# A change to a kernel

A Trainium2 kernel in raw Bass. Each change is traced through the code before it is run; then its result is given, and at the end why.

## The inputs

From the reference program:

~~~python
kernel_name = 'mk_flamingo_gated_d1_seqx_r4_6d3a7f'
~~~

The reference program's inputs, by name, type and shape:

~~~text
x: float32 [16, 128, 256]
ctx_1024: float32 [16, 128, 256]
g_xattn: float32 [1]
g_ffn: float32 [1]
L0_xattn_Wq: float32 [256, 256]
L0_xattn_Wk: float32 [256, 256]
L0_xattn_Wv: float32 [256, 256]
L0_xattn_Wo: float32 [256, 256]
L0_ffn_w1: float32 [1024, 256]
L0_ffn_conv_w: float32 [1024, 1, 3]
L0_ffn_conv_b: float32 [1024]
L0_ffn_w2: float32 [256, 1024]
~~~

## The kernel

This version passes the check below. Parts that the changes do not touch are left out, as marked.

~~~python
from contextlib import ExitStack
import concourse.bass as bass
from concourse import mybir
F32 = mybir.dt.float32
F32R = mybir.dt.float32r
BF16 = mybir.dt.bfloat16
ALU = mybir.AluOpType
ACT = mybir.ActivationFunctionType
AX = mybir.AxisListType
P = 128
NB = 16
D = 256
KD = D // P
NH = 16
DH = D // NH
HID = 1024
NC_ = HID // P
NG = 4
GH = NH // NG
ROW = P // NG
VW = DH + 1
AVW = P
PARTS = 3
SB = 4
GT = SB * P
NGRP = NB // SB
EPS_LN = 1e-5
EPS_Q = 1e-5
QMAX = 127.0
TILES = (3, 3, 2, 0)
ROUND = 12582912.0
def wait(eng, sem, value):
    if isinstance(value, int) and value <= 0:
        return
    eng.wait_ge(sem, value)
def apart(eng, passed):
    eng.sem_inc(passed, 1)
def build(nc, x, ctxT, wqT, wkT, wvT, woT, w1T, w2T, cwb, gates, out):
    with ExitStack() as stack:
        def sb(name, shape, dt=F32):
            return stack.enter_context(nc.sbuf_tensor(name, shape, dt))
        def ps(name, cols):
            return stack.enter_context(nc.psum_tensor(name, [P, cols], F32))
        def sem(name):
            return stack.enter_context(nc.semaphore(name))
        ident = sb("ident", [P, P])
        ident16 = sb("ident16", [P, P], BF16)
        ones = sb("ones", [P, P])
# ... lines 49 to 54 left out
        wq = sb("wq", [P, KD * D])
        wk = sb("wk", [P, KD * D])
        wv = sb("wv", [P, KD * D])
        wo = sb("wo", [P, KD * D])
        w1f = sb("w1f", [P, KD * HID])
        w2f = sb("w2f", [P, NC_ * D])
        w1q = sb("w1q", [P, KD * HID], BF16)
        w2q = sb("w2q", [P, NC_ * D], BF16)
        conv = sb("conv", [P, 4 * NC_])
        gate_row = sb("gate_row", [1, 2])
        gate = sb("gate", [P, 2])
        abs_sum = sb("abs_sum", [P, 2])
        w_mean = sb("w_mean", [P, 2])
        w_scale = sb("w_scale", [P, 2])
        w_deq = sb("w_deq", [P, 2])
# ... lines 70 to 78 left out
        QT = [sb(f"QT{i}", [P, KD * P]) for i in range(2)]
        KT = [sb(f"KT{i}", [P, KD * 2 * P]) for i in range(2)]
        QTr = sb("QTr", [P, KD * P], F32R)
        KTr = sb("KTr", [P, KD * 2 * P], F32R)
        V = [sb(f"V{i}", [P, (NH - 1) * VW + AVW]) for i in range(2)]
# ... lines 84 to 100 left out
        y = sb("y", [P, NGRP * NC_ * GT])
        z = [sb(f"z{i}", [P, HID]) for i in range(2)]
        zmax = [sb(f"zmax{i}", [P, 4]) for i in range(2)]
        zdeq = [sb(f"zdeq{i}", [P, 1]) for i in range(2)]
        zq = [sb(f"zq{i}", [P, HID]) for i in range(2)]
        zqT = [sb(f"zqT{i}", [P, HID], BF16) for i in range(2)]
        ps_max2 = ps("ps_max2", 1024)
# ... lines 108 to 110 left out
        ps_av = ps("ps_av", 512)
        ps_out = ps("ps_out", 512)
# ... lines 113 to 116 left out
        ps_xqT = ps_out[:, 0:PARTS * KD * P // 2].bitcast(BF16)
        ps_setup = ps_proj[:, 0:4]
        ps_z, ps_zq = ps_score, ps_proj
        ps_f = [ps_av[:, 0:D], ps_out[:, 0:D]]
        ps_zl = [ps_score, ps_max2]
        ident_zero, ident_done, ident16_done, const_done = (
            sem("ident_zero"), sem("ident_done"), sem("ident16_done"), sem("const_done"))
# ... lines 124 to 127 left out
        wk_in, wv_in, wq_in, wo_in = sem("wk_in"), sem("wv_in"), sem("wq_in"), sem("wo_in")
        small_in, gate_in, xres_in, w1_in, w2_in = (
            sem("small_in"), sem("gate_in"), sem("xres_in"), sem("w1_in"), sem("w2_in"))
        abs_done, sums_ready, gate_ready, gate_done = (
            sem("abs_done"), sem("sums_ready"), sem("gate_ready"), sem("gate_done"))
        mean_done, scale_done, deq_done, wq1_step, wq2_step = (
            sem("mean_done"), sem("scale_done"), sem("deq_done"), sem("wq1_step"), sem("wq2_step"))
        st1_done, mv1_done, var1_done, rstd1_done, xn_done = (
            sem("st1_done"), sem("mv1_done"), sem("var1_done"), sem("rstd1_done"), sem("xn_done"))
        xT_ready, xT_done, kv_ready, k_done, v_done, q_ready, q_done = (
            sem("xT_ready"), sem("xT_done"), sem("kv_ready"), sem("k_done"), sem("v_done"), sem("q_ready"), sem("q_done"))
        kr_done, qr_done, max_ready, max_done, neg_hi, neg_done, mT_ready, mT_done = (
            sem("kr_done"), sem("qr_done"), sem("max_ready"), sem("max_done"), sem("neg_hi"),
            sem("neg_done"), sem("mT_ready"), sem("mT_done"))
# ... lines 142 to 147 left out
        hi_done, rest_step, parts_done, xq_ready, xq_done = (
            sem("hi_done"), sem("rest_step"), sem("parts_done"), sem("xq_ready"), sem("xq_done"))
        h_ready, tap1_done, tap0_done, conv_done, z_done = (
            sem("h_ready"), sem("tap1_done"), sem("tap0_done"), sem("conv_done"), sem("z_done"))
        zT_ready, zmax_step, zs_done, zdeq_done, zq_done, zqT_ready, zqT_done, f_ready, res_done = (
            sem("zT_ready"), sem("zmax_step"), sem("zs_done"), sem("zdeq_done"), sem("zq_done"),
            sem("zqT_ready"), sem("zqT_done"), sem("f_ready"), sem("res_done"))
        w1q_done, w2q_done = sem("w1q_done"), sem("w2q_done")
        gp_passed, dve_passed, act_passed = sem("gp_passed"), sem("dve_passed"), sem("act_passed")
        stored, const_ones, mask_done, rest_mid = (
            sem("stored"), sem("const_ones"), sem("mask_done"), sem("rest_mid"))
# ... lines 159 to 162 left out
        def _(sp):
            def load_x(b, p):
                wait(sp, xn_done, b - 1)
                sp.dma_start(xin[p][:, :], x[bass.ds(b * P, P), :]).then_inc(x_in[p], 16)
            def load_c(b, p):
                wait(sp, kv_ready, b - 1)
                sp.dma_start(cin[p][:, :], ctxT[bass.ds(b * P, P), :]).then_inc(c_in[p], 16)
            load_x(0, 0)
            load_c(0, 0)
            tiled = "(k p) n -> p k n"
            sp.dma_start(wk[:, :].rearrange("p (k n) -> p k n", k=KD), wkT.rearrange(tiled, p=P)).then_inc(wk_in, 16)
            sp.dma_start(wv[:, :].rearrange("p (k n) -> p k n", k=KD), wvT.rearrange(tiled, p=P)).then_inc(wv_in, 16)
            sp.dma_start(wq[:, :].rearrange("p (k n) -> p k n", k=KD), wqT.rearrange(tiled, p=P)).then_inc(wq_in, 16)
            load_x(1, 1)
            load_c(1, 1)
            sp.dma_start(conv[:, :], cwb).then_inc(small_in, 16)
            sp.dma_start(gate_row[:, :], gates).then_inc(gate_in, 16)
            sp.dma_start(wo[:, :].rearrange("p (k n) -> p k n", k=KD), woT.rearrange(tiled, p=P)).then_inc(wo_in, 16)
            sp.dma_start(xres[:, :].rearrange("p (b n) -> p b n", b=NB),
                         x.rearrange("(b p) n -> p b n", p=P)).then_inc(xres_in, 16)
            sp.dma_start(w1f[:, :].rearrange("p (k n) -> p k n", k=KD), w1T.rearrange(tiled, p=P)).then_inc(w1_in, 16)
            sp.dma_start(w2f[:, :].rearrange("p (k n) -> p k n", k=NC_), w2T.rearrange(tiled, p=P)).then_inc(w2_in, 16)
            with sp.Fori(2, NB - 1, 2) as i:
                for p in range(2):
                    load_x(i + p, p)
                    load_c(i + p, p)
            with sp.Fori(0, NB) as v:
                sp.wait_ge(res_done, v + 1)
                sp.dma_start(out[bass.ds(v * P, P), :], xres[:, bass.ds(v * D, D)]).then_inc(stored, 16)
            sp.wait_ge(stored, 16 * NB)
        @block.gpsimd
        def _(gp):
            gp.memset(ident[:, :], 0.0).then_inc(ident_zero, 1)
            gp.memset(minus_half[:, :], -0.5).then_inc(const_done, 1)
            gp.memset(minus_round[:, :], -ROUND).then_inc(const_done, 1)
            gp.memset(plus_round[:, :], ROUND).then_inc(const_done, 1)
            gp.wait_ge(ident_zero, 1)
            gp.affine_select(out=ident[:, :], in_=ident[:, :], compare_op=ALU.not_equal, fill=1.0, base=0,
# ... lines 201 to 208 left out
            def inv_std1(b):
                inv_std(b, mv1, var1, rstd1, mv1_done, var1_done, rstd1_done)
            def inv_std2(b):
                inv_std(b, mv2, var2, rstd2, mv2_done, var2_done, rstd2_done)
# ... lines 213 to 220 left out
            def split(b):
                hi, mid, lo = (xpart[:, i * D:(i + 1) * D] for i in range(PARTS))
                gp.wait_ge(hi_done, b + 1)
                gp.tensor_tensor(xrest[:, :], xdq[:, :], hi, ALU.subtract).then_inc(rest_step, 1)
                gp.wait_ge(rest_step, b + 1)
                apart(gp, gp_passed)
                gp.tensor_copy(mid, xrest[:, :]).then_inc(rest_mid, 1)
                gp.wait_ge(rest_mid, b + 1)
                gp.tensor_tensor(lo, xrest[:, :], mid, ALU.subtract).then_inc(parts_done, 1)
            def step(b, p, a=True, ln=True, c=True, d=True):
                if ln:
                    inv_std1(b + 2)
                if a:
                    round_qk(b + 1, 1 - p)
                if d:
                    split(b - 2)
                if c:
                    inv_std2(b - 1)
            inv_std1(0)
            inv_std1(1)
            round_qk(0, 0)
            step(0, 0, c=False, d=False)
            step(1, 1, d=False)
            step(2, 0)
# ... lines 245 to 254 left out
        def _(pe):
            def x_transpose(b, p):
                pe.wait_ge(xn_done, b + 1)
                wait(pe, q_done, b)
                for t in range(KD):
                    mm = pe.transpose(ps_xT[:, t * P:(t + 1) * P], xn[p][:, t * P:(t + 1) * P], ident[:, :])
                mm.then_inc(xT_ready, 1)
            def project_k(b, p):
                pe.wait_ge(c_in[p], loads(b, p))
                wait(pe, v_done, b)
                for t in range(KD):
                    for k in range(KD):
                        pe.matmul(ps_k[:, t * P:(t + 1) * P], wk[:, k * D + t * P:k * D + (t + 1) * P],
                                  cin[p][:, k * P:(k + 1) * P], start=(k == 0), stop=(k == KD - 1))
            def project_v(b, p):
                for k in range(KD):
                    mm = pe.matmul(ps_v, cin[p][:, k * P:(k + 1) * P], wv[:, k * D:(k + 1) * D],
                                   start=(k == 0), stop=(k == KD - 1))
                mm.then_inc(kv_ready, 1)
            def project_q(b):
                pe.wait_ge(xT_done, b + 1)
                for t in range(KD):
                    for k in range(KD):
                        mm = pe.matmul(ps_q[:, t * P:(t + 1) * P], wq[:, k * D + t * P:k * D + (t + 1) * P],
                                       xnT[:, k * P:(k + 1) * P], start=(k == 0), stop=(k == KD - 1))
                mm.then_inc(q_ready, 1)
            def row_scores(b, g):
                pe.wait_ge(kr_done, b + 1)
                pe.wait_ge(qr_done, b + 1)
                wait(pe, max_done, NG * b + g - 1)
                rows = slice(g * ROW, (g + 1) * ROW)
                for t in range(KD):
                    mm = pe.matmul(ps_max[g % 2][:, t * 2 * P:(t + 1) * 2 * P], QTr[rows, t * P:(t + 1) * P],
                                   KTr[rows, t * 2 * P:(t + 1) * 2 * P], start=True, stop=True)
                mm.then_inc(max_ready, 1)
            def max_transpose(b):
                pe.wait_ge(neg_done, b + 1)
                wait(pe, exp_done, NG * b - 1)
                pe.transpose(ps_maxT, negmax[:, :], ident16[:, :]).then_inc(mT_ready, 1)
# ... lines 294 to 316 left out
            def att_transpose(b):
                pe.wait_ge(att_done, b + 1)
                wait(pe, xq_done, b - 1)
                for t in range(KD):
                    mm = pe.transpose(ps_aT[:, t * P:(t + 1) * P], att[:, t * P:(t + 1) * P], ident[:, :])
                mm.then_inc(aT_ready, 1)
            def project_out(b):
                pe.wait_ge(aT_done, b + 1)
                for t in range(KD):
                    mm = pe.matmul(ps_o, attT[:, t * P:(t + 1) * P], wo[:, t * D:(t + 1) * D],
                                   start=(t == 0), stop=(t == KD - 1))
                mm.then_inc(o_ready, 1)
            def part_transpose(b):
                pe.wait_ge(parts_done, b + 1)
                pe.wait_ge(x1_done, min(b + 2, NB) if isinstance(b, int) else b + 2)
                for i in range(PARTS * KD):
                    mm = pe.transpose(ps_xqT[:, i * P:(i + 1) * P], xpart[:, i * P:(i + 1) * P], ident16[:, :])
                mm.then_inc(xq_ready, 1)
            def step(b, p, a=True, c=True, d=True, extra=lambda k: None):
                n, np_ = b + 1, 1 - p
                if a:
                    x_transpose(n, np_)
                    project_k(n, np_)
                max_transpose(b)
                if a:
                    project_v(n, np_)
                    project_q(n)
                extra(0)
# ... lines 345 to 367 left out
                if a:
                    row_scores(n, 3)
            def hidden(G, c):
                wait(pe, conv_done, NC_ * G + c - 1)
                for i in range(PARTS):
                    for k in range(KD):
                        mm = pe.matmul(ps_max[c % 2], w1q[:, k * HID + c * P:k * HID + (c + 1) * P],
                                       xqT[:, bass.ds((i * KD + k) * NB * P + G * GT, GT)],
                                       start=(i == 0 and k == 0), stop=(i == PARTS - 1 and k == KD - 1))
                mm.then_inc(h_ready, 1)
            def first_tiles(k):
                if k == 0:
                    pe.wait_ge(w1q_done, 1)
                for c in (2 * k, 2 * k + 1):
                    hidden(0, c)
            pe.wait_ge(ident_done, 1)
            x_transpose(0, 0)
            pe.wait_ge(wk_in, 16)
            project_k(0, 0)
            pe.wait_ge(wv_in, 16)
            project_v(0, 0)
            pe.wait_ge(wq_in, 16)
            project_q(0)
            for g in range(NG):
                row_scores(0, g)
            pe.wait_ge(gate_in, 16)
            pe.wait_ge(const_ones, 1)
            pe.wait_ge(v_done, 1)
            pe.matmul(ps_setup[:, 0:2], ones[0:1, :], gate_row[:, :], start=True, stop=True).then_inc(gate_ready, 1)
            pe.wait_ge(ident16_done, 1)
            pe.wait_ge(pick_w_done, 1)
            pe.wait_ge(v_ones, 2)
            pe.wait_ge(gate_done, 1)
            step(0, 0, c=False, d=False)
            pe.wait_ge(wo_in, 16)
            step(1, 1, d=False)
            pe.wait_ge(abs_done, 1)
            pe.wait_ge(v_done, 3)
            pe.matmul(ps_setup[:, 2:4], ones[:, :], abs_sum[:, :], start=True, stop=True).then_inc(sums_ready, 1)
            pe.wait_ge(mean_done, 1)
            step(2, 0)
            step(3, 1)
            with pe.Fori(4, NB - 3, 2) as i:
                step(i, 0)
                step(i + 1, 1)
            step(NB - 2, 0)
            step(NB - 1, 1, a=False, extra=first_tiles)
            att_transpose(NB - 1)
            project_out(NB - 1)
            part_transpose(NB - 2)
            part_transpose(NB - 1)
            def z_transpose(G, j, bank):
                pe.wait_ge(z_done, SB * G + j + 1)
                for c in range(NC_):
                    mm = pe.transpose(bank[:, c * P:(c + 1) * P], z[j % 2][:, c * P:(c + 1) * P], ident[:, :])
                mm.then_inc(zT_ready, 1)
            def zq_transpose(G, j):
                pe.wait_ge(zq_done, SB * G + j + 1)
                for c in range(NC_):
                    mm = pe.transpose(ps_zq[:, c * P:(c + 1) * P], zq[j % 2][:, c * P:(c + 1) * P], ident[:, :])
                mm.then_inc(zqT_ready, 1)
            def project_down(G, j):
                pe.wait_ge(zqT_done, SB * G + j + 1)
                for c in range(NC_):
                    mm = pe.matmul(ps_f[j % 2], zqT[j % 2][:, c * P:(c + 1) * P], w2q[:, c * D:(c + 1) * D],
                                   start=(c == 0), stop=(c == NC_ - 1))
                mm.then_inc(f_ready, 1)
            pe.wait_ge(xq_done, NB)
            pe.wait_ge(w2q_done, 1)
            with pe.Fori(0, NGRP - 1) as G:
                tile = 0
                for j in range(SB):
                    z_transpose(G, j, ps_z)
                    for c in range(tile, tile + TILES[j]):
                        hidden(G + 1, c)
                    tile += TILES[j]
                    zq_transpose(G, j)
                    project_down(G, j)
            last = NGRP - 1
            z_transpose(last, 0, ps_zl[0])
            for j in range(SB):
                if j + 1 < SB:
                    z_transpose(last, j + 1, ps_zl[(j + 1) % 2])
                zq_transpose(last, j)
                project_down(last, j)
        @block.scalar
        def _(act):
            def x_copy(b):
                act.wait_ge(xT_ready, b + 1)
                act.activation(xnT[:, :], ps_xT, ACT.Copy).then_inc(xT_done, 1)
            def kv_copy(b, p):
                act.wait_ge(kv_ready, b + 1)
                wait(act, score_ready, NG * (b - 1))
                wait(act, kr_done, b - 1)
                for e in range(2):
                    ac = act.activation(KT[p][:, :].rearrange("p (t e k) -> p t e k", t=KD, e=2)[:, :, e, :],
                                        ps_k.rearrange("p (t k) -> p t k", t=KD), ACT.Copy,
                                        scale=head_mask[:, e:e + 1])
                ac.then_inc(k_done, 1)
                wait(act, av_ready, NG * (b - 1))
                act.activation(V[p][:, 0:NH * VW].rearrange("p (h w) -> p h w", w=VW)[:, :, 0:DH],
                               ps_v.rearrange("p (h w) -> p h w", w=DH), ACT.Copy).then_inc(v_done, 1)
            def q_copy(b, p):
                act.wait_ge(q_ready, b + 1)
                wait(act, qr_done, b - 1)
                act.activation(QT[p][:, :], ps_q, ACT.Copy).then_inc(q_done, 1)
            def max_copy(b, p):
                act.wait_ge(mT_ready, b + 1)
                act.activation(maxT[p][:, :], ps_maxT, ACT.Copy).then_inc(mT_done, 1)
            def exponent(b, g):
                act.wait_ge(score_ready, NG * b + g + 1)
                wait(act, av_ready, NG * (b - 1) + g + 1)
                act.activation(prob[g][:, :], ps_score[:, (g % 2) * 512:(g % 2 + 1) * 512], ACT.Exp,
                               scale=DH ** -0.5).then_inc(exp_done, 1)
            def att_copy(b):
                act.wait_ge(aT_ready, b + 1)
                wait(act, o_ready, b)
                act.activation(attT[:, :], ps_aT, ACT.Copy).then_inc(aT_done, 1)
            def step(b, p, a=True, c=True, extra=lambda k: None):
                n, np_ = b + 1, 1 - p
                if a:
                    x_copy(n)
                max_copy(b, p)
                if a:
                    kv_copy(n, np_)
                    q_copy(n, np_)
                extra(0)
                exponent(b, 0)
                if c:
                    att_copy(b - 1)
                exponent(b, 1)
                extra(1)
                exponent(b, 2)
                extra(2)
                exponent(b, 3)
                extra(3)
            def middle_tap(H, c):
                act.wait_ge(h_ready, NC_ * H + c + 1)
                apart(act, act_passed)
                act.activation(y[:, bass.ds((H * NC_ + c) * GT, GT)], ps_max[c % 2], ACT.Identity,
                               bias=conv[:, 4 * c + 3:4 * c + 4],
                               scale=conv[:, 4 * c + 1:4 * c + 2]).then_inc(tap1_done, 1)
            def first_tiles(k):
                for c in (2 * k, 2 * k + 1):
                    middle_tap(0, c)
            x_copy(0)
            act.wait_ge(mask_done, 1)
            act.wait_ge(v_ones, 2)
            kv_copy(0, 0)
            q_copy(0, 0)
            act.wait_ge(gate_ready, 1)
            act.activation(gate[:, :], ps_setup[:, 0:2], ACT.Tanh).then_inc(gate_done, 1)
            step(0, 0, c=False)
            act.wait_ge(w1_in, 16)
            act.activation(y[:, 0:KD * HID], w1f[:, :], ACT.Abs, accum_out=abs_sum[:, 0:1])
            act.wait_ge(w2_in, 16)
            act.activation(y[:, KD * HID:2 * KD * HID], w2f[:, :], ACT.Abs,
                           accum_out=abs_sum[:, 1:2]).then_inc(abs_done, 1)
            step(1, 1)
            step(2, 0)
            step(3, 1)
            with act.Fori(4, NB - 3, 2) as i:
                step(i, 0)
                step(i + 1, 1)
            step(NB - 2, 0)
            act.wait_ge(small_in, 16)
            step(NB - 1, 1, a=False, extra=first_tiles)
            att_copy(NB - 1)
            def silu(G, j):
                act.wait_ge(conv_done, NC_ * (G + 1))
                apart(act, act_passed)
                act.activation(z[j % 2][:, :].rearrange("p (c n) -> p c n", n=P),
                               y[:, bass.ds(G * NC_ * GT, NC_ * GT)].rearrange("p (c s n) -> p s c n", c=NC_, n=P)[:, j],
                               ACT.Silu).then_inc(z_done, 1)
            def quantise(G, j, bank):
                act.wait_ge(zs_done, SB * G + j + 1)
                act.activation(zq[j % 2][:, :], bank[:, :], ACT.Identity, bias=plus_round[:, :],
                               scale=zmax[j % 2][:, 2:3]).then_inc(zq_done, 1)
            def quantised_copy(G, j):
                act.wait_ge(zqT_ready, SB * G + j + 1)
                act.activation(zqT[j % 2][:, :], ps_zq[:, :], ACT.Identity,
                               bias=minus_round[:, :]).then_inc(zqT_done, 1)
            act.wait_ge(const_done, 3)
            silu(0, 0)
            with act.Fori(0, NGRP - 1) as G:
                tile = 0
                for j in range(SB):
                    for c in range(tile, tile + TILES[j]):
                        middle_tap(G + 1, c)
                        if c == tile:
                            quantise(G, j, ps_z)
                    if not TILES[j]:
                        quantise(G, j, ps_z)
                    tile += TILES[j]
                    silu(G + (j + 1) // SB, (j + 1) % SB)
                    quantised_copy(G, j)
            last = NGRP - 1
            for j in range(SB):
                if j + 1 < SB:
                    silu(last, j + 1)
                quantise(last, j, ps_zl[j % 2])
                quantised_copy(last, j)
        @block.vector
        def _(dve):
            def at(b):
                return xres[:, bass.ds(b * D, D)]
            def norm_stats1(b, p):
                dve.wait_ge(x_in[p], loads(b, p))
                dve.bn_stats(stats1[:, :], xin[p][:, :]).then_inc(st1_done, 1)
                dve.wait_ge(st1_done, b + 1)
                apart(dve, dve_passed)
                dve.bn_aggr(mv1[:, :], stats1[:, :]).then_inc(mv1_done, 1)
            def norm1(b, p):
                dve.wait_ge(rstd1_done, b + 1)
                wait(dve, xT_ready, b - 1)
                dve.tensor_scalar(xn[p][:, :], xin[p][:, :], mv1[:, 0:1], rstd1[:, :],
                                  ALU.subtract, ALU.mult).then_inc(xn_done, 1)
            def row_max(b, g):
                dve.wait_ge(max_ready, NG * b + g + 1)
                dve.tensor_reduce(smax[:, g * GH:(g + 1) * GH],
                                  ps_max[g % 2].rearrange("p (j k) -> p j k", j=GH),
                                  AX.X, ALU.max).then_inc(max_done, 1)
# ... lines 590 to 606 left out
            def residual1(b):
                dve.wait_ge(o_ready, b + 1)
                dve.scalar_tensor_tensor(at(b), ps_o, gate[:, 0:1], at(b), ALU.mult, ALU.add).then_inc(x1_done, 1)
                dve.wait_ge(x1_done, b + 1)
                apart(dve, dve_passed)
                dve.bn_stats(stats2[:, :], at(b)).then_inc(st2_done, 1)
                dve.wait_ge(st2_done, b + 1)
                apart(dve, dve_passed)
                dve.bn_aggr(mv2[:, :], stats2[:, :]).then_inc(mv2_done, 1)
# ... lines 616 to 638 left out
            def part_copy(b):
                dve.wait_ge(xq_ready, b + 1)
                dve.tensor_copy(xqT[:, :].rearrange("p (i n) -> p i n", n=NB * P)[:, :, bass.ds(b * P, P)],
                                ps_xqT.rearrange("p (i n) -> p i n", n=P)).then_inc(xq_done, 1)
            def step(b, p, a=True, ln=True, c=True, d=True, extra=lambda k: None):
                n = b + 1
                if ln:
                    norm_stats1(b + 2, p)
                if d:
                    quantise1(b - 2)
                if ln:
                    norm1(b + 2, p)
                extra(0)
                if a:
                    row_max(n, 0)
                if c:
                    residual1(b - 1)
                extra(1)
                if a:
                    row_max(n, 1)
                extra(2)
                if d:
                    part_copy(b - 2)
                if a:
                    row_max(n, 2)
                extra(3)
                if a:
                    row_max(n, 3)
                    negate_max(n)
                normalise(b)
            def outer_taps(H, c):
                h3 = ps_max[c % 2].rearrange("p (s n) -> p s n", n=P)
                y3 = y[:, bass.ds((H * NC_ + c) * GT, GT)].rearrange("p (s n) -> p s n", n=P)
                dve.wait_ge(tap1_done, NC_ * H + c + 1)
                dve.scalar_tensor_tensor(y3[:, :, 1:P], h3[:, :, 0:P - 1], conv[:, 4 * c:4 * c + 1], y3[:, :, 1:P],
                                         ALU.mult, ALU.add).then_inc(tap0_done, 1)
                dve.wait_ge(tap0_done, NC_ * H + c + 1)
                dve.scalar_tensor_tensor(y3[:, :, 0:P - 1], h3[:, :, 1:P], conv[:, 4 * c + 2:4 * c + 3],
                                         y3[:, :, 0:P - 1], ALU.mult, ALU.add).then_inc(conv_done, 1)
            def first_tiles(k):
                for c in (2 * k, 2 * k + 1):
                    outer_taps(0, c)
            def ternary(wf, wt, i, step_done, done):
                dve.wait_ge(scale_done, 1)
                dve.tensor_scalar(wf[:, :], wf[:, :], w_scale[:, i:i + 1], 1.0, ALU.mult, ALU.min).then_inc(step_done, 1)
                dve.wait_ge(step_done, 1)
                dve.tensor_scalar(wf[:, :], wf[:, :], -1.0, ROUND, ALU.max, ALU.add).then_inc(step_done, 1)
                dve.wait_ge(step_done, 2)
                dve.tensor_scalar(wt[:, :], wf[:, :], ROUND, None, ALU.subtract).then_inc(done, 1)
            norm_stats1(0, 0)
            norm1(0, 0)
            norm_stats1(1, 1)
            norm1(1, 1)
            dve.memset(ones[:, :], 1.0).then_inc(const_ones, 1)
            dve.memset(negmax[:, :], 0.0).then_inc(negmax_zero, 1)
            for i in range(2):
                dve.memset(V[i][:, NH * VW:], 0.0)
                dve.memset(V[i][:, 0:NH * VW].rearrange("p (h w) -> p h w", w=VW)[:, :, DH:VW], 1.0).then_inc(v_ones, 1)
            dve.wait_ge(ident_done, 1)
            dve.tensor_copy(ident16[:, :], ident[:, :]).then_inc(ident16_done, 1)
            dve.tensor_reduce(head_mask[:, :], ident[:, :].rearrange("p (g e d) -> p e g d", e=2, d=DH),
                              AX.XY, ALU.add).then_inc(mask_done, 1)
            dve.tensor_reduce(pick[:, :], ident[:, :].rearrange("p (g q s j) -> p q j g s", q=4, s=2, j=GH)[:, 0],
                              AX.XY, ALU.add).then_inc(pick_done, 1)
            dve.wait_ge(pick_done, 1)
            dve.wait_ge(const_ones, 1)
            for j in range(GH):
                ins = dve.tensor_scalar(pick_w[:, j * P:(j + 1) * P], ones[:, :], pick[:, j:j + 1], None, ALU.mult)
            ins.then_inc(pick_w_done, 1)
            for g in range(NG):
                row_max(0, g)
            dve.wait_ge(negmax_zero, 1)
            negate_max(0)
            dve.wait_ge(gate_done, 1)
            step(0, 0, c=False, d=False)
            dve.wait_ge(xres_in, 16)
            step(1, 1, d=False)
            dve.wait_ge(sums_ready, 1)
            dve.tensor_scalar(w_mean[:, :], ps_setup[:, 2:4], 1.0 / (HID * D), EPS_Q,
                              ALU.mult, ALU.max).then_inc(mean_done, 1)
            dve.wait_ge(mean_done, 1)
            dve.reciprocal(w_scale[:, :], w_mean[:, :]).then_inc(scale_done, 1)
            dve.tensor_scalar(w_deq[:, 0:1], w_mean[:, 1:2], gate[:, 1:2], 1.0 / QMAX,
                              ALU.mult, ALU.mult).then_inc(deq_done, 1)
            step(2, 0)
            ternary(w1f, w1q, 0, wq1_step, w1q_done)
            step(3, 1)
            ternary(w2f, w2q, 1, wq2_step, w2q_done)
            with dve.Fori(4, NB - 3, 2) as i:
                step(i, 0)
                step(i + 1, 1)
            step(NB - 2, 0, ln=False)
            dve.wait_ge(small_in, 16)
            step(NB - 1, 1, a=False, ln=False, extra=first_tiles)
            quantise1(NB - 2)
            residual1(NB - 1)
            part_copy(NB - 2)
            quantise1(NB - 1)
            part_copy(NB - 1)
            def token_scale(G, j, bank):
                v = SB * G + j
                dve.wait_ge(zT_ready, v + 1)
                dve.tensor_reduce(zmax[j % 2][:, 0:1], bank[:, :], AX.X, ALU.max,
                                  apply_absolute_value=True).then_inc(zmax_step, 1)
                dve.wait_ge(zmax_step, 3 * v + 1)
                dve.tensor_scalar(zmax[j % 2][:, 1:2], zmax[j % 2][:, 0:1], EPS_Q, None, ALU.max).then_inc(zmax_step, 1)
                dve.wait_ge(zmax_step, 3 * v + 2)
                dve.reciprocal(zmax[j % 2][:, 3:4], zmax[j % 2][:, 1:2]).then_inc(zmax_step, 1)
                dve.tensor_scalar(zdeq[j % 2][:, :], zmax[j % 2][:, 1:2], w_deq[:, 0:1], None, ALU.mult).then_inc(zdeq_done, 1)
                dve.wait_ge(zmax_step, 3 * v + 3)
                dve.tensor_scalar(zmax[j % 2][:, 2:3], zmax[j % 2][:, 3:4], QMAX, None, ALU.mult).then_inc(zs_done, 1)
            def residual2(G, j):
                v = SB * G + j
                dve.wait_ge(f_ready, v + 1)
                dve.wait_ge(zdeq_done, v + 1)
                dve.scalar_tensor_tensor(at(v), ps_f[j % 2], zdeq[j % 2][:, :], at(v),
                                         ALU.mult, ALU.add).then_inc(res_done, 1)
            dve.wait_ge(deq_done, 1)
            with dve.Fori(0, NGRP - 1) as G:
                tile = 0
                for j in range(SB):
                    token_scale(G, j, ps_z)
                    for c in range(tile, tile + TILES[j]):
                        outer_taps(G + 1, c)
                    tile += TILES[j]
                    residual2(G, j)
            last = NGRP - 1
            token_scale(last, 0, ps_zl[0])
            for j in range(SB):
                if j + 1 < SB:
                    token_scale(last, j + 1, ps_zl[(j + 1) % 2])
                residual2(last, j)
def kernel(x, ctx_1024, g_xattn, g_ffn, L0_xattn_Wq, L0_xattn_Wk, L0_xattn_Wv, L0_xattn_Wo,
           L0_ffn_w1, L0_ffn_conv_w, L0_ffn_conv_b, L0_ffn_w2):
    import numpy as np
# ... lines 774 to 794 left out
    aps = [nc.dram_tensor(k, v.shape, F32, kind="ExternalInput").ap() for k, v in arrays.items()]
    out = nc.dram_tensor("out", (NB * P, D), F32, kind="ExternalOutput").ap()
# ... lines 797 to 800 left out
~~~

## The check

Each version is built for the chip and then run in the instruction-level simulator with its race detector on. The run must end, and the outputs must be finite and agree with the reference within bounds. A version can fail by a data race, a semaphore race, a deadlock, NaN or inf, wrong values, a read of memory that it has not written, or a refusal by the build. The simulator fills memory that was never written with NaN and refuses most reads of bytes that still belong to an earlier tile.

## Change 1, to the kernel above

~~~diff
--- before.py
+++ after.py
@@ -27,7 +27,9 @@
 EPS_LN = 1e-5
 EPS_Q = 1e-5
 QMAX = 127.0
-TILES = (3, 3, 2, 0)
+TILES = (3, 2, 2, 1)
+WARM = 14
+PIECES = 4
 ROUND = 12582912.0
 def wait(eng, sem, value):
     if isinstance(value, int) and value <= 0:
@@ -117,7 +119,7 @@
         ps_xqT = ps_out[:, 0:PARTS * KD * P // 2].bitcast(BF16)
         ps_setup = ps_proj[:, 0:4]
         ps_z, ps_zq = ps_score, ps_proj
-        ps_f = [ps_av[:, 0:D], ps_out[:, 0:D]]
+        ps_f = ps_av[:, 0:D]
         ps_zl = [ps_score, ps_max2]
         ident_zero, ident_done, ident16_done, const_done = (
             sem("ident_zero"), sem("ident_done"), sem("ident16_done"), sem("const_done"))
@@ -152,7 +154,7 @@
         zT_ready, zmax_step, zs_done, zdeq_done, zq_done, zqT_ready, zqT_done, f_ready, res_done = (
             sem("zT_ready"), sem("zmax_step"), sem("zs_done"), sem("zdeq_done"), sem("zq_done"),
             sem("zqT_ready"), sem("zqT_done"), sem("f_ready"), sem("res_done"))
-        w1q_done, w2q_done = sem("w1q_done"), sem("w2q_done")
+        w1q_done, w2q_done, zqT_half = sem("w1q_done"), sem("w2q_done"), sem("zqT_half")
         gp_passed, dve_passed, act_passed = sem("gp_passed"), sem("dve_passed"), sem("act_passed")
         stored, const_ones, mask_done, rest_mid = (
             sem("stored"), sem("const_ones"), sem("mask_done"), sem("rest_mid"))
@@ -167,22 +169,28 @@
             def load_c(b, p):
                 wait(sp, kv_ready, b - 1)
                 sp.dma_start(cin[p][:, :], ctxT[bass.ds(b * P, P), :]).then_inc(c_in[p], 16)
+            tiled = "(k p) n -> p k n"
+            def load_w(dst, src, k, done):
+                sp.dma_start(dst[:, :].rearrange("p (k n) -> p k n", k=k), src.rearrange(tiled, p=P)).then_inc(done, 16)
             load_x(0, 0)
             load_c(0, 0)
-            tiled = "(k p) n -> p k n"
-            sp.dma_start(wk[:, :].rearrange("p (k n) -> p k n", k=KD), wkT.rearrange(tiled, p=P)).then_inc(wk_in, 16)
-            sp.dma_start(wv[:, :].rearrange("p (k n) -> p k n", k=KD), wvT.rearrange(tiled, p=P)).then_inc(wv_in, 16)
-            sp.dma_start(wq[:, :].rearrange("p (k n) -> p k n", k=KD), wqT.rearrange(tiled, p=P)).then_inc(wq_in, 16)
+            load_w(wk, wkT, KD, wk_in)
+            load_w(wv, wvT, KD, wv_in)
+            load_w(wq, wqT, KD, wq_in)
             load_x(1, 1)
             load_c(1, 1)
+            sp.dma_start(gate_row[:, :], gates).then_inc(gate_in, 16)
+            load_w(w1f, w1T, KD, w1_in)
+            load_x(2, 0)
+            load_w(w2f, w2T, NC_, w2_in)
+            load_w(wo, woT, KD, wo_in)
+            load_c(2, 0)
+            load_x(3, 1)
             sp.dma_start(conv[:, :], cwb).then_inc(small_in, 16)
-            sp.dma_start(gate_row[:, :], gates).then_inc(gate_in, 16)
-            sp.dma_start(wo[:, :].rearrange("p (k n) -> p k n", k=KD), woT.rearrange(tiled, p=P)).then_inc(wo_in, 16)
             sp.dma_start(xres[:, :].rearrange("p (b n) -> p b n", b=NB),
                          x.rearrange("(b p) n -> p b n", p=P)).then_inc(xres_in, 16)
-            sp.dma_start(w1f[:, :].rearrange("p (k n) -> p k n", k=KD), w1T.rearrange(tiled, p=P)).then_inc(w1_in, 16)
-            sp.dma_start(w2f[:, :].rearrange("p (k n) -> p k n", k=NC_), w2T.rearrange(tiled, p=P)).then_inc(w2_in, 16)
-            with sp.Fori(2, NB - 1, 2) as i:
+            load_c(3, 1)
+            with sp.Fori(4, NB - 1, 2) as i:
                 for p in range(2):
                     load_x(i + p, p)
                     load_c(i + p, p)
@@ -238,7 +246,6 @@
                     inv_std2(b - 1)
             inv_std1(0)
             inv_std1(1)
-            round_qk(0, 0)
             step(0, 0, c=False, d=False)
             step(1, 1, d=False)
             step(2, 0)
@@ -332,13 +339,13 @@
                 for i in range(PARTS * KD):
                     mm = pe.transpose(ps_xqT[:, i * P:(i + 1) * P], xpart[:, i * P:(i + 1) * P], ident16[:, :])
                 mm.then_inc(xq_ready, 1)
-            def step(b, p, a=True, c=True, d=True, extra=lambda k: None):
+            def step(b, p, a=True, proj=True, c=True, d=True, extra=lambda k: None):
                 n, np_ = b + 1, 1 - p
-                if a:
+                if a and proj:
                     x_transpose(n, np_)
                     project_k(n, np_)
                 max_transpose(b)
-                if a:
+                if a and proj:
                     project_v(n, np_)
                     project_q(n)
                 extra(0)
@@ -377,10 +384,12 @@
                 mm.then_inc(h_ready, 1)
             def first_tiles(k):
                 if k == 0:
-                    pe.wait_ge(w1q_done, 1)
+                    pe.wait_ge(w1q_done, PIECES)
                 for c in (2 * k, 2 * k + 1):
                     hidden(0, c)
             pe.wait_ge(ident_done, 1)
+            for i in range(WARM):
+                pe.matmul(ps_av[:, 0:P], ident[:, :], ident[:, :], start=True, stop=True)
             x_transpose(0, 0)
             pe.wait_ge(wk_in, 16)
             project_k(0, 0)
@@ -388,23 +397,28 @@
             project_v(0, 0)
             pe.wait_ge(wq_in, 16)
             project_q(0)
-            for g in range(NG):
-                row_scores(0, g)
+            project_k(1, 1)
+            x_transpose(1, 1)
+            row_scores(0, 0)
+            project_v(1, 1)
+            row_scores(0, 1)
+            project_q(1)
+            row_scores(0, 2)
+            row_scores(0, 3)
             pe.wait_ge(gate_in, 16)
             pe.wait_ge(const_ones, 1)
-            pe.wait_ge(v_done, 1)
-            pe.matmul(ps_setup[:, 0:2], ones[0:1, :], gate_row[:, :], start=True, stop=True).then_inc(gate_ready, 1)
+            pe.wait_ge(v_done, 2)
+            pe.matmul(ps_setup[:, 0:2], ones[0:1, :], gate_row[:, :], start=True, stop=True)
+            pe.wait_ge(abs_done, 1)
+            pe.matmul(ps_setup[:, 2:4], ones[:, :], abs_sum[:, :], start=True, stop=True).then_inc(sums_ready, 1)
             pe.wait_ge(ident16_done, 1)
             pe.wait_ge(pick_w_done, 1)
             pe.wait_ge(v_ones, 2)
+            step(0, 0, proj=False, c=False, d=False)
+            pe.wait_ge(wo_in, 16)
             pe.wait_ge(gate_done, 1)
-            step(0, 0, c=False, d=False)
-            pe.wait_ge(wo_in, 16)
+            pe.wait_ge(mean_done, 1)
             step(1, 1, d=False)
-            pe.wait_ge(abs_done, 1)
-            pe.wait_ge(v_done, 3)
-            pe.matmul(ps_setup[:, 2:4], ones[:, :], abs_sum[:, :], start=True, stop=True).then_inc(sums_ready, 1)
-            pe.wait_ge(mean_done, 1)
             step(2, 0)
             step(3, 1)
             with pe.Fori(4, NB - 3, 2) as i:
@@ -412,10 +426,6 @@
                 step(i + 1, 1)
             step(NB - 2, 0)
             step(NB - 1, 1, a=False, extra=first_tiles)
-            att_transpose(NB - 1)
-            project_out(NB - 1)
-            part_transpose(NB - 2)
-            part_transpose(NB - 1)
             def z_transpose(G, j, bank):
                 pe.wait_ge(z_done, SB * G + j + 1)
                 for c in range(NC_):
@@ -426,30 +436,52 @@
                 for c in range(NC_):
                     mm = pe.transpose(ps_zq[:, c * P:(c + 1) * P], zq[j % 2][:, c * P:(c + 1) * P], ident[:, :])
                 mm.then_inc(zqT_ready, 1)
-            def project_down(G, j):
+            def project_down(G, j, split=False):
+                wait(pe, res_done, SB * G + j)
                 pe.wait_ge(zqT_done, SB * G + j + 1)
+                if split:
+                    pe.wait_ge(zqT_half, j + 1)
                 for c in range(NC_):
-                    mm = pe.matmul(ps_f[j % 2], zqT[j % 2][:, c * P:(c + 1) * P], w2q[:, c * D:(c + 1) * D],
+                    mm = pe.matmul(ps_f, zqT[j % 2][:, c * P:(c + 1) * P], w2q[:, c * D:(c + 1) * D],
                                    start=(c == 0), stop=(c == NC_ - 1))
                 mm.then_inc(f_ready, 1)
-            pe.wait_ge(xq_done, NB)
-            pe.wait_ge(w2q_done, 1)
-            with pe.Fori(0, NGRP - 1) as G:
+            def slots(G, extra=lambda j, k: None):
                 tile = 0
                 for j in range(SB):
                     z_transpose(G, j, ps_z)
-                    for c in range(tile, tile + TILES[j]):
+                    hidden(G + 1, tile)
+                    extra(j, 0)
+                    if j > 0:
+                        project_down(G, j - 1)
+                    for c in range(tile + 1, tile + TILES[j]):
                         hidden(G + 1, c)
                     tile += TILES[j]
+                    extra(j, 1)
                     zq_transpose(G, j)
-                    project_down(G, j)
+                project_down(G, SB - 1)
+            def last_sequences(j, k):
+                if (j, k) == (0, 0):
+                    att_transpose(NB - 1)
+                if (j, k) == (0, 1):
+                    project_out(NB - 1)
+                if (j, k) == (1, 0):
+                    part_transpose(NB - 2)
+                if (j, k) == (2, 1):
+                    part_transpose(NB - 1)
+            pe.wait_ge(w2q_done, PIECES)
+            slots(0, last_sequences)
+            pe.wait_ge(xq_done, NB)
+            with pe.Fori(1, NGRP - 1) as G:
+                slots(G)
             last = NGRP - 1
             z_transpose(last, 0, ps_zl[0])
             for j in range(SB):
                 if j + 1 < SB:
                     z_transpose(last, j + 1, ps_zl[(j + 1) % 2])
+                if j > 0:
+                    project_down(last, j - 1, split=True)
                 zq_transpose(last, j)
-                project_down(last, j)
+            project_down(last, SB - 1, split=True)
         @block.scalar
         def _(act):
             def x_copy(b):
@@ -483,12 +515,12 @@
                 act.wait_ge(aT_ready, b + 1)
                 wait(act, o_ready, b)
                 act.activation(attT[:, :], ps_aT, ACT.Copy).then_inc(aT_done, 1)
-            def step(b, p, a=True, c=True, extra=lambda k: None):
+            def step(b, p, a=True, proj=True, c=True, extra=lambda k: None):
                 n, np_ = b + 1, 1 - p
-                if a:
+                if a and proj:
                     x_copy(n)
                 max_copy(b, p)
-                if a:
+                if a and proj:
                     kv_copy(n, np_)
                     q_copy(n, np_)
                 extra(0)
@@ -515,14 +547,17 @@
             act.wait_ge(v_ones, 2)
             kv_copy(0, 0)
             q_copy(0, 0)
-            act.wait_ge(gate_ready, 1)
-            act.activation(gate[:, :], ps_setup[:, 0:2], ACT.Tanh).then_inc(gate_done, 1)
-            step(0, 0, c=False)
             act.wait_ge(w1_in, 16)
             act.activation(y[:, 0:KD * HID], w1f[:, :], ACT.Abs, accum_out=abs_sum[:, 0:1])
+            x_copy(1)
+            kv_copy(1, 1)
+            q_copy(1, 1)
             act.wait_ge(w2_in, 16)
             act.activation(y[:, KD * HID:2 * KD * HID], w2f[:, :], ACT.Abs,
                            accum_out=abs_sum[:, 1:2]).then_inc(abs_done, 1)
+            act.wait_ge(sums_ready, 1)
+            act.activation(gate[:, :], ps_setup[:, 0:2], ACT.Tanh).then_inc(gate_done, 1)
+            step(0, 0, proj=False, c=False)
             step(1, 1)
             step(2, 0)
             step(3, 1)
@@ -532,7 +567,6 @@
             step(NB - 2, 0)
             act.wait_ge(small_in, 16)
             step(NB - 1, 1, a=False, extra=first_tiles)
-            att_copy(NB - 1)
             def silu(G, j):
                 act.wait_ge(conv_done, NC_ * (G + 1))
                 apart(act, act_passed)
@@ -543,30 +577,40 @@
                 act.wait_ge(zs_done, SB * G + j + 1)
                 act.activation(zq[j % 2][:, :], bank[:, :], ACT.Identity, bias=plus_round[:, :],
                                scale=zmax[j % 2][:, 2:3]).then_inc(zq_done, 1)
-            def quantised_copy(G, j):
+            def quantised_copy(G, j, n=HID):
                 act.wait_ge(zqT_ready, SB * G + j + 1)
-                act.activation(zqT[j % 2][:, :], ps_zq[:, :], ACT.Identity,
+                act.activation(zqT[j % 2][:, 0:n], ps_zq[:, 0:n], ACT.Identity,
                                bias=minus_round[:, :]).then_inc(zqT_done, 1)
             act.wait_ge(const_done, 3)
-            silu(0, 0)
-            with act.Fori(0, NGRP - 1) as G:
+            def slots(G, extra=lambda j, k: None):
                 tile = 0
                 for j in range(SB):
-                    for c in range(tile, tile + TILES[j]):
+                    middle_tap(G + 1, tile)
+                    extra(j, 0)
+                    quantise(G, j, ps_z)
+                    if j + 1 < SB:
+                        silu(G, j + 1)
+                    for c in range(tile + 1, tile + TILES[j]):
                         middle_tap(G + 1, c)
-                        if c == tile:
-                            quantise(G, j, ps_z)
-                    if not TILES[j]:
-                        quantise(G, j, ps_z)
+                    if j + 1 == SB:
+                        silu(G + 1, 0)
                     tile += TILES[j]
-                    silu(G + (j + 1) // SB, (j + 1) % SB)
+                    extra(j, 1)
                     quantised_copy(G, j)
+            def last_sequences(j, k):
+                if (j, k) == (0, 0):
+                    att_copy(NB - 1)
+            silu(0, 0)
+            slots(0, last_sequences)
+            with act.Fori(1, NGRP - 1) as G:
+                slots(G)
             last = NGRP - 1
+            silu(last, 1)
             for j in range(SB):
-                if j + 1 < SB:
-                    silu(last, j + 1)
                 quantise(last, j, ps_zl[j % 2])
-                quantised_copy(last, j)
+                if j + 2 < SB:
+                    silu(last, j + 2)
+                quantised_copy(last, j, HID // 2)
         @block.vector
         def _(dve):
             def at(b):
@@ -678,13 +722,15 @@
             def first_tiles(k):
                 for c in (2 * k, 2 * k + 1):
                     outer_taps(0, c)
-            def ternary(wf, wt, i, step_done, done):
+            def ternary(k, wf, wt, i, step_done, done):
+                n = KD * HID // PIECES
+                wf, wt = wf[:, k * n:(k + 1) * n], wt[:, k * n:(k + 1) * n]
                 dve.wait_ge(scale_done, 1)
-                dve.tensor_scalar(wf[:, :], wf[:, :], w_scale[:, i:i + 1], 1.0, ALU.mult, ALU.min).then_inc(step_done, 1)
-                dve.wait_ge(step_done, 1)
-                dve.tensor_scalar(wf[:, :], wf[:, :], -1.0, ROUND, ALU.max, ALU.add).then_inc(step_done, 1)
-                dve.wait_ge(step_done, 2)
-                dve.tensor_scalar(wt[:, :], wf[:, :], ROUND, None, ALU.subtract).then_inc(done, 1)
+                dve.tensor_scalar(wf, wf, w_scale[:, i:i + 1], 1.0, ALU.mult, ALU.min).then_inc(step_done, 1)
+                dve.wait_ge(step_done, 2 * k + 1)
+                dve.tensor_scalar(wf, wf, -1.0, ROUND, ALU.max, ALU.add).then_inc(step_done, 1)
+                dve.wait_ge(step_done, 2 * k + 2)
+                dve.tensor_scalar(wt, wf, ROUND, None, ALU.subtract).then_inc(done, 1)
             norm_stats1(0, 0)
             norm1(0, 0)
             norm_stats1(1, 1)
@@ -705,36 +751,33 @@
             for j in range(GH):
                 ins = dve.tensor_scalar(pick_w[:, j * P:(j + 1) * P], ones[:, :], pick[:, j:j + 1], None, ALU.mult)
             ins.then_inc(pick_w_done, 1)
+            dve.wait_ge(k_done, 1)
+            dve.tensor_copy(KTr[:, :], KT[0][:, :]).then_inc(kr_done, 1)
+            dve.wait_ge(q_done, 1)
+            dve.tensor_copy(QTr[:, :], QT[0][:, :]).then_inc(qr_done, 1)
             for g in range(NG):
                 row_max(0, g)
             dve.wait_ge(negmax_zero, 1)
             negate_max(0)
-            dve.wait_ge(gate_done, 1)
             step(0, 0, c=False, d=False)
-            dve.wait_ge(xres_in, 16)
-            step(1, 1, d=False)
             dve.wait_ge(sums_ready, 1)
             dve.tensor_scalar(w_mean[:, :], ps_setup[:, 2:4], 1.0 / (HID * D), EPS_Q,
                               ALU.mult, ALU.max).then_inc(mean_done, 1)
             dve.wait_ge(mean_done, 1)
+            dve.wait_ge(gate_done, 1)
             dve.reciprocal(w_scale[:, :], w_mean[:, :]).then_inc(scale_done, 1)
             dve.tensor_scalar(w_deq[:, 0:1], w_mean[:, 1:2], gate[:, 1:2], 1.0 / QMAX,
                               ALU.mult, ALU.mult).then_inc(deq_done, 1)
-            step(2, 0)
-            ternary(w1f, w1q, 0, wq1_step, w1q_done)
-            step(3, 1)
-            ternary(w2f, w2q, 1, wq2_step, w2q_done)
+            dve.wait_ge(xres_in, 16)
+            step(1, 1, d=False)
+            step(2, 0, extra=lambda k: ternary(k, w1f, w1q, 0, wq1_step, w1q_done))
+            step(3, 1, extra=lambda k: ternary(k, w2f, w2q, 1, wq2_step, w2q_done))
             with dve.Fori(4, NB - 3, 2) as i:
                 step(i, 0)
                 step(i + 1, 1)
             step(NB - 2, 0, ln=False)
             dve.wait_ge(small_in, 16)
             step(NB - 1, 1, a=False, ln=False, extra=first_tiles)
-            quantise1(NB - 2)
-            residual1(NB - 1)
-            part_copy(NB - 2)
-            quantise1(NB - 1)
-            part_copy(NB - 1)
             def token_scale(G, j, bank):
                 v = SB * G + j
                 dve.wait_ge(zT_ready, v + 1)
@@ -751,23 +794,46 @@
                 v = SB * G + j
                 dve.wait_ge(f_ready, v + 1)
                 dve.wait_ge(zdeq_done, v + 1)
-                dve.scalar_tensor_tensor(at(v), ps_f[j % 2], zdeq[j % 2][:, :], at(v),
+                dve.scalar_tensor_tensor(at(v), ps_f, zdeq[j % 2][:, :], at(v),
                                          ALU.mult, ALU.add).then_inc(res_done, 1)
             dve.wait_ge(deq_done, 1)
-            with dve.Fori(0, NGRP - 1) as G:
+            def slots(G, extra=lambda j, k: None):
                 tile = 0
                 for j in range(SB):
                     token_scale(G, j, ps_z)
-                    for c in range(tile, tile + TILES[j]):
+                    outer_taps(G + 1, tile)
+                    extra(j, 0)
+                    if j > 0:
+                        residual2(G, j - 1)
+                    for c in range(tile + 1, tile + TILES[j]):
                         outer_taps(G + 1, c)
                     tile += TILES[j]
-                    residual2(G, j)
+                    extra(j, 1)
+                residual2(G, SB - 1)
+            def last_sequences(j, k):
+                if (j, k) == (0, 0):
+                    quantise1(NB - 2)
+                if (j, k) == (0, 1):
+                    residual1(NB - 1)
+                if (j, k) == (1, 1):
+                    part_copy(NB - 2)
+                    quantise1(NB - 1)
+                if (j, k) == (2, 1):
+                    part_copy(NB - 1)
+            slots(0, last_sequences)
+            with dve.Fori(1, NGRP - 1) as G:
+                slots(G)
             last = NGRP - 1
             token_scale(last, 0, ps_zl[0])
             for j in range(SB):
                 if j + 1 < SB:
                     token_scale(last, j + 1, ps_zl[(j + 1) % 2])
-                residual2(last, j)
+                if j > 0:
+                    residual2(last, j - 1)
+                dve.wait_ge(zqT_ready, SB * last + j + 1)
+                dve.tensor_scalar(zqT[j % 2][:, HID // 2:HID], ps_zq[:, HID // 2:HID], ROUND, None,
+                                  ALU.subtract).then_inc(zqT_half, 1)
+            residual2(last, SB - 1)
 def kernel(x, ctx_1024, g_xattn, g_ffn, L0_xattn_Wq, L0_xattn_Wk, L0_xattn_Wv, L0_xattn_Wo,
            L0_ffn_w1, L0_ffn_conv_w, L0_ffn_conv_b, L0_ffn_w2):
     import numpy as np
~~~

### Trace

1. Hunks in order.
- Constants: `TILES` becomes (3,2,2,1), sum 8; `WARM`, `PIECES` added.
- PSUM: `ps_f` becomes one region, `ps_av[:, 0:D]`; new semaphore `zqT_half`.
- SP: loads reordered, blocks 2 and 3 peeled, loop starts at 4.
- GpSimd: `round_qk(0, 0)` removed.
- PE: `proj` flag, `w1q_done` and `w2q_done` at 4, warm-up matmuls, block 1 projected in the prologue, setup matmuls joined, tail of blocks 14 and 15 moved into `slots(0)`, `project_down` one slot later.
- ACT: matching prologue, gate after `sums_ready`, `slots`, last group with half copies.
- DVE: `ternary` in pieces, KTr/QTr copies for block 0, `slots`, last group with half copies and a delayed `residual2`.

2. SP. Does a load wait for something behind it? `load_x(2, 0)` waits `xn_done` 1, from `norm1(0, 0)`, which needs only x 0. `load_c(2, 0)` waits `kv_ready` 1 and `load_c(3, 1)` waits 2, from `project_v(1, 1)`. That follows `row_scores(0, 0)`, which needs the DVE copies of K and Q 0. All weights used up to there are issued earlier. The loop 4, 6, ..., 14 covers blocks 4 to 15.

3. Prologue on PE and ACT. `project_k(1, 1)` waits `v_done` 1; `x_transpose(1, 1)` waits `q_done` 1; `project_q(1)` waits `xT_done` 2, from `x_copy(1)` after the first Abs, which needs `w1_in`, already issued. `kv_copy(1, 1)` has waits at 0 and writes KT[1], V[1]. The setup matmuls wait `v_done` 2, then `abs_done`. `step(0, proj=False)` skips exactly the parts already issued, on both engines.

4. `ps_setup` has readers on ACT (columns 0:2) and DVE (2:4), both after `sums_ready`. Can they collide in the bank? DVE reads after its `step(0)`, whose `normalise(0)` belongs after the attention product; ACT issues the Tanh before its `exponent(0, ...)`, on a strict FIFO. The deciding line inside `normalise` is left out. PE then holds at `gate_done` and `mean_done` before projecting block 2, so the region is not overwritten early.

5. KTr and QTr of block 0 now come from DVE: `dve.wait_ge(k_done, 1)`, copy, `kr_done`; the same for Q. Later increments of these semaphores come from GpSimd `round_qk(1, ...)`. Its waits are left out; whether they order it behind the DVE increments cannot be read here.

6. `ternary`: n = 2048/4 = 512. Piece k waits 2k+1 and 2k+2 of `step_done`; two increments per piece give 1..8, and `done` reaches 4 = `PIECES`. `extra` is called for k = 0..3 in the DVE step. The counts agree.

7. `slots(0)`, slot 0. PE: z_transpose 0, hidden(1,0) at `conv_done` 7, att_transpose(15), hidden(1,1) at 8, hidden(1,2) at 9, project_out(15), zq_transpose. DVE: token_scale, outer_taps(1,0), quantise1(14), two more taps, residual1(15). ACT: tap (1,0), att_copy(15), quantise, silu(0,1), two taps, quantised_copy. Each wait is met by something earlier on the other queue. The tap (1,0) raises `conv_done` to 9 before hidden(1,2).

8. Slots 1 and 2. `part_transpose(14)` waits `x1_done` 16, raised in slot 0. `project_down(0, 0)` follows and waits `zqT_done` 1. DVE residual2(0,0) frees DVE for tap (1,4), part_copy(14), quantise1(15). `part_transpose(15)` comes after hidden(1,6) and needs `parts_done` 16; GpSimd gets it from quantise1(15). No cycle. hidden(1, c) reads xqT blocks 4 to 7; `att_transpose(14)` already waited `xq_done` 13. Groups 2 and 3 follow `pe.wait_ge(xq_done, NB)`.

9. Single `ps_f`. Is it rewritten before it is read? `wait(pe, res_done, SB * G + j)`: for v = 5 it wants 5, so residual2 of v = 4 is complete. In slot j, DVE gives residual2(j-1) before the later tiles, and PE needs only residual2(j-2) for project_down(j-1). Closed.

10. ps_zq: zq_transpose(G,j) follows project_down(G,j-1), which waits `zqT_done`, and in the last group `zqT_half` too. Halves 0:512 and 512:1024 are different banks, so ACT and DVE read apart. DVE converts in SBUF bf16 from one PSUM input, which is legal. z and zq buffers: silu(j+1) follows quantise(j), after z_transpose(j-1). Closed.

11. zdeq has two buffers. In `slots`, token_scale(G,j) writes zdeq[j%2], then residual2(G,j-1) reads the other one, and residual2(G,3) precedes the next group's token_scale. Does the last group keep that distance? It looks one ahead and one behind at once:
- before the loop: token_scale(3,0) writes zdeq[0], v = 12, `zdeq_done` 13.
- j = 0: token_scale(3,1) writes zdeq[1], v = 13.
- j = 1: token_scale(3,2) writes zdeq[0], v = 14, `zdeq_done` 15; then `residual2(last, j - 1)`, v = 12, reads `zdeq[0]`.
- j = 2: token_scale(3,3) writes zdeq[1], v = 15; then residual2 for v = 13 reads zdeq[1].
The scales of v = 12 and 13 are overwritten before use, on every schedule. In the code before, residual2(last,j) came right after token_scale(last,j+1), a distance of one.

12. Is the overwrite even ordered with the read? residual2 for v = 12 waits `zdeq_done` 13, which was met before the write raising it to 15. Its other wait is `f_ready` 13, from project_down(3,0), which depends on zqT halves of sequence 0 and on `res_done` 12. The DVE waits in token_scale(3,2) are on `zT_ready`, ahead of the zdeq write, and on `zmax_step` up to the reciprocal, issued before the zdeq write. So nothing waited for covers that write. The Trainium skill's Vector page says the pipeline DRAIN does not make a same-engine read-after-write safe, and one of its measured stale cases is exactly a [P,1] scalar operand; it adds that one intervening op removed the staleness on silicon, and here the `zmax` column 2 operation intervenes. The kernel itself still waits for such pairs across intervening operations: `dve.wait_ge(const_ones, 1)`, `dve.wait_ge(deq_done, 1)`, `dve.wait_ge(zmax_step, 3 * v + 3)`. Those lines suggest the race detector counts a same-engine write on DVE as landed only after a wait or an explicit drain.

13. Remaining: does the last group hang? PE zT(3,2) needs silu(3,2), which follows quantise(3,0); DVE waits `zqT_ready` 13, then token_scale(3,2). project_down(3,0) needs both halves, both issued by then. It proceeds to the end.

14. Weighing. The certain fault is zdeq: block 12's and 13's outputs take the scale of 14 and 15. It appears first as an unordered write and read of zdeq[0] on DVE, met by the race detector before any comparison of outputs; if the detector accepted queue order, the outputs of two blocks would be wrong instead. Unseen `round_qk` waits are a lesser doubt. The forecast is a data race, with wrong values as the alternative.

Verdict before the run: it fails with a data race (chance of passing: 4 in 100).

### Result

The version failed with a data race.

~~~text
RaceCondition: Single-core race (core 0)
READ(zdeq0) without proper synchronization with prior op WRITE(zdeq0) which is DVE instruction #577, but this READ is only synchronized with DVE instructions through #576.
Prior Instruction I-3562 : DVE TensorScalarPtr out=[dt.float32@zdeq0_set:[[1, 128], [1, 1]]] in=[dt.float32@zmax0_set+1:[[4, 128], [1, 1]], dt.float32@w_deq_set:[[2, 128], [1, 1]]] op0=AluOpType.mult reverse0=False op1=AluOpType.bypass reverse1=False apply_transpose=False is_tensor_scalar_addr=False is_scalar_tensor_tensor=False is_tensor_tensor_scan=False negate_second_output=False  update:S[zdeq_done]++1
Current Instruction I-3567 : DVE TensorScalarPtr wait:S[zdeq_done]>=13 out=[dt.float32@xres_set+3072:[[4096, 128], [1, 256]]] in=[dt.float32@ps_av_set:[[512, 128], [1, 256]], dt.float32@zdeq0_set:[[1, 128], [1, 1]], dt.float32@xres_set+3072:[[4096, 128], [1, 256]]] op0=AluOpType.mult reverse0=False op1=AluOpType.add reverse1=False apply_transpose=False is_tensor_scalar_addr=False is_scalar_tensor_tensor=True is_tensor_tensor_scan=False negate_second_output=False  update:S[res_done]++1
~~~

## Trying a fix

Steps 11 and 12 found it. The message's WRITE, DVE #577 (I-3562), is `token_scale(last, 2)` filling `zdeq0`; I-3567 is `residual2(last, 0)`, whose `zdeq_done` wait of 13 counts the earlier write. Four scale buffers keep the look-ahead order; no other pair rotates too far.

~~~diff
--- before.py
+++ after.py
@@ -104,5 +104,5 @@
         z = [sb(f"z{i}", [P, HID]) for i in range(2)]
         zmax = [sb(f"zmax{i}", [P, 4]) for i in range(2)]
-        zdeq = [sb(f"zdeq{i}", [P, 1]) for i in range(2)]
+        zdeq = [sb(f"zdeq{i}", [P, 1]) for i in range(SB)]
         zq = [sb(f"zq{i}", [P, HID]) for i in range(2)]
         zqT = [sb(f"zqT{i}", [P, HID], BF16) for i in range(2)]
@@ -788,5 +788,5 @@
                 dve.wait_ge(zmax_step, 3 * v + 2)
                 dve.reciprocal(zmax[j % 2][:, 3:4], zmax[j % 2][:, 1:2]).then_inc(zmax_step, 1)
-                dve.tensor_scalar(zdeq[j % 2][:, :], zmax[j % 2][:, 1:2], w_deq[:, 0:1], None, ALU.mult).then_inc(zdeq_done, 1)
+                dve.tensor_scalar(zdeq[j][:, :], zmax[j % 2][:, 1:2], w_deq[:, 0:1], None, ALU.mult).then_inc(zdeq_done, 1)
                 dve.wait_ge(zmax_step, 3 * v + 3)
                 dve.tensor_scalar(zmax[j % 2][:, 2:3], zmax[j % 2][:, 3:4], QMAX, None, ALU.mult).then_inc(zs_done, 1)
@@ -795,5 +795,5 @@
                 dve.wait_ge(f_ready, v + 1)
                 dve.wait_ge(zdeq_done, v + 1)
-                dve.scalar_tensor_tensor(at(v), ps_f, zdeq[j % 2][:, :], at(v),
+                dve.scalar_tensor_tensor(at(v), ps_f, zdeq[j][:, :], at(v),
                                          ALU.mult, ALU.add).then_inc(res_done, 1)
             dve.wait_ge(deq_done, 1)
~~~

Each sequence of a group now owns its scale, so `zdeq_done` 13 covers the only write of `zdeq0` in the last group, and its next reuse comes a whole group later. No wait or count changes, so no new deadlock arises. The cost is two [P, 1] tensors of 4 bytes per partition. The halves of `zqT` recount cleanly; what remains is a fault in the last group or in the values that the stop hid. Chance of passing: 89 in 100.

The patched version passed the check.

The pass confirms that a scale buffer per sequence of a group cures the race, and the output comparison found both blocks in bounds; the patched version was not run on a chip. It keeps every overlap and gives up only two [P, 1] tensors. Three buffers indexed by sequence would also hold, as would issuing `residual2(last, j - 1)` before `token_scale(last, j + 1, ...)`, at the cost of that look-ahead.

## Why change 1 failed

The checker's rule, which its message shows at work on these two DVE instructions, is that a same-engine write on DVE counts as landed only once a wait or an explicit drain covers it. A wait alone would have left v = 12 using the scale of v = 14.

A chip would be harmed too by the code's own logic: its queue is in order (not run). Before the change, only `token_scale(last, j + 1)` stood between a scale's write and its read by `residual2(last, j)`, which two buffers hold.

The trace in hindsight. The forecast was right, by the true cause: step 11 found the overwrite and step 12 the missing order. One statement is too wide: step 10 says "silu(j+1) follows quantise(j)", but in the last group `silu(last, 1)` precedes `quantise(last, 0)` and the loop issues `silu(last, j + 2)` after `quantise(last, j)`. The z buffers still hold there. Step 12 inferred the checker's rule from waits in the kernel; the message bears it out for these two DVE instructions. Steps 4 and 5 left doubts on unprinted lines of `normalise` and `round_qk`; the pass of the patched version settles them for the simulator.

To carry over. When a consumer is moved later in a software pipeline, count for each rotating buffer how many producer writes now fall between a value's write and its read, separately for the peeled last group, where the producer may also run ahead.
